# A change to a kernel

A Trainium2 kernel in Tile for eight cores. Each change is traced through the code before it is run; then its result is given, and at the end why.

## The kernel

This version passes the check below. Parts that the changes do not touch are left out, as marked.

~~~python
from contextlib import ExitStack
import ml_dtypes
import numpy as np
from concourse import mybir
BF = mybir.dt.bfloat16
FH = mybir.dt.float16
F32 = mybir.dt.float32
AF = mybir.ActivationFunctionType
ALU = mybir.AluOpType
AX = mybir.AxisListType
ET = mybir.EngineType
EXPSET = "natural_log_exp_and_others"
GELUSET = "gelu_and_others"
NEG = -1e30
LNS = 2.0 ** 24
# ... lines 16 to 44 left out
    for col in range(256):
# ... lines 46 to 61 left out
        self.alts, self.deps, self.ps, self.tbl, self.release = alts, deps, ps, tbl, release
class Graph:
    def __init__(self):
        self.ops = []
    def op(self, eng, cost, fn, deps=(), ps=(), tbl=None, release=0.0, alts=()):
# ... lines 67 to 69 left out
        for p in o.ps:
            p.users.append(o)
            p.id = p.users[0].id * 4 + o.ps.index(p) if len(p.users) == 1 else p.id
        self.ops.append(o)
        return o
def build(E):
    G = Graph()
    op = G.op
    def PB():
        return Ps("big")
    def PM():
        return Ps("sm")
    def big(p):
        return E.big[p.slot]
# ... lines 84 to 143 stand in the diff
        tl = []
        for qk in range(2):
            tq = []
            for a in range(2):
                col = 4 * qk + 2 * l
# ... lines 149 to 164 stand in the diff
        for a in range(2):
            def f(l=l, a=a):
                E.POOL.tensor_copy(
                    out=E.wqp[l][:].rearrange("p (g a) (h d) -> p g a h d", a=2, h=4)[:, :, a],
                    in_=E.wq[l][:, 0:1024].rearrange("p (g h a d) -> p g a h d", g=4, h=4, a=2)[:, :, a],
                )
            def f2(l=l, a=a):
                E.DVE.tensor_copy(
                    out=E.wqp[l][:].rearrange("p (g a) (h d) -> p g a h d", a=2, h=4)[:, :, a],
                    in_=E.wq[l][:, 0:1024].rearrange("p (g h a d) -> p g a h d", g=4, h=4, a=2)[:, :, a],
                )
            pl.append(op("POOL", 0.55, f, release=(4.4 if l == 0 else 11.0), alts=[("DVE", 0.26, f2)]))
# ... lines 177 to 183 stand in the diff
        def f(l=l, p=p):
            for a in range(2):
                for c in range(3):
                    o = sm(p)[0:114, 3 * a + c : 3 * a + c + 1]
                    E.PE.matmul(o, lhsT=E.w1[l][:, a, 114 * c : 114 * c + 114], rhs=E.lnbb[:, l : l + 1],
                                start=True, stop=False, skip_group_check=True)
                    E.PE.matmul(o, lhsT=E.b1raw[:, l, a, 114 * c : 114 * c + 114], rhs=E.onesrow[:, 0:1],
                                start=False, stop=True, skip_group_check=True)
        t = op("PE", 1.3, f, [o_vt], [p], release=10.0 + 4 * l)
        def f(l=l, p=p):
            E.DVE.tensor_copy(out=E.b1c[:, l].rearrange("p a c -> p (a c)"), in_=sm(p)[0:114, 0:6])
        b1c_o.append(op("DVE", 0.08, f, [t], [p]))
    xT_o, xb_o = [], []
    for s in range(2):
        def f(s=s):
            for i in (2 * s, 2 * s + 1):
                E.POOL.tensor_scalar(
# ... lines 201 to 207 stand in the diff
                E.PE.transpose(sm(p)[:, 128 * u : 128 * u + 128], E.xn[:, 2 * s + u, :], E.eyef[:])
        t = op("PE", 0.43, f, [a], [p], release=10.0)
        def f(s=s, p=p):
            E.ACT.activation(
                out=E.xT[s][:].rearrange("p (t u) -> p u t", u=2),
                in_=sm(p)[:, 0:256].rearrange("p (u t) -> p u t", u=2), func=AF.Copy,
            )
        def f2(s=s, p=p):
            E.DVE.tensor_copy(
                out=E.xT[s][:].rearrange("p (t u) -> p u t", u=2),
# ... lines 218 to 220 left out
        def f(s=s):
            E.POOL.tensor_copy(out=E.xb[s][:], in_=E.xT[s][:])
        def f2(s=s):
            E.ACT.activation(out=E.xb[s][:], in_=E.xT[s][:], func=AF.Copy)
        xb_o.append(op("POOL", 0.4, f, [xT_o[s]], alts=[("ACT", 0.31, f2)]))
    def f():
        E.POOL.tensor_copy(out=E.wdf[:], in_=E.wdec[:])
        E.POOL.tensor_copy(out=E.woh[:], in_=E.wout[:])
    o_wd = op("POOL", 0.7, f, release=12.0)
    p = PM()
    def f(p=p):
        for k in range(2):
            E.PE.transpose(sm(p, FH)[:, 128 * k : 128 * k + 128], E.woh[:, 128 * k : 128 * k + 128], E.eye)
    t = op("PE", 0.22, f, [o_wd], [p])
    def f(p=p):
        E.DVE.tensor_copy(out=E.wT[:].rearrange("p a b -> p (a b)"), in_=sm(p, FH)[:, 0:256])
    o_wT = op("DVE", 0.2, f, [t], [p])
    sts_o = []
    for s in range(2):
        p = PM()
        def f(s=s, p=p):
            for u in range(2):
                E.PE.transpose(sm(p, FH)[:, 128 * u : 128 * u + 128], E.xb[s][:, 128 * u : 128 * u + 128], E.eye)
        t = op("PE", 0.22, f, [xb_o[s]], [p])
        def f(s=s, p=p):
            E.DVE.tensor_copy(out=E.xnat[s][:].rearrange("p a b -> p (a b)"), in_=sm(p, FH)[:, 0:256])
        def f2(s=s, p=p):
            E.ACT.activation(out=E.xnat[s][:].rearrange("p a b -> p (a b)"), in_=sm(p, FH)[:, 0:256], func=AF.Copy)
        o_xn = op("DVE", 0.2, f, [t], [p], alts=[("ACT", 0.264, f2)])
        p = PM()
        def f(s=s, p=p):
            E.PE.matmul(sm(p)[:, 0:256], lhsT=E.wdf[:], rhs=E.xT[s][:], start=True, stop=True)
        t = op("PE", 0.85, f, [xT_o[s], o_wd], [p])
        def f(s=s, p=p):
            E.ACT.activation(out=E.qf[s][:], in_=sm(p)[:, 0:256], func=AF.Copy)
        def f2(s=s, p=p):
            E.DVE.tensor_copy(out=E.qf[s][:], in_=sm(p)[:, 0:256])
        t = op("ACT", 0.264, f, [t], [p], alts=[("DVE", 0.33, f2)])
        p = PM()
        def f(s=s, p=p):
            x, qf, ps = E.xT[s], E.qf[s], sm(p)
            kw = dict(skip_group_check=True)
# ... lines 263 to 270 left out
            def f(s=s, p=p, u=u, sl=sl):
                E.DVE.tensor_reduce(out=E.nm[s][:, u : u + 1], in_=sm(p)[:, sl], axis=AX.X, op=ALU.max, negate=True)
            m = op("DVE", 0.2 + 0.13 * u, f, [t], [p])
            def f(s=s, p=p, u=u, sl=sl):
                E.ACT.activation(out=E.pr[s][:, sl], in_=sm(p)[:, sl], func=AF.Exp, bias=E.nm[s][:, u : u + 1],
                                 accum_out=E.nm[s][:, 2 + u : 3 + u])
# ... lines 277 to 285 left out
        def f(s=s, p=p):
            for k in range(3):
                E.PE.transpose(sm(p, FH)[:, 128 * k : 128 * k + 128], E.pr[s][:, 128 * k : 128 * k + 128], E.eye)
        t = op("PE", 0.32, f, [t], [p])
        def f(s=s, p=p):
            E.DVE.tensor_copy(out=E.prT[s][:], in_=sm(p, FH)[:, 0:384])
        def f2(s=s, p=p):
            E.ACT.activation(out=E.prT[s][:], in_=sm(p, FH)[:, 0:384], func=AF.Copy)
        t = op("DVE", 0.27, f, [t], [p], alts=[("ACT", 0.37, f2)])
        p = PM()
        def f(s=s, p=p):
            pc, prT, kw = sm(p), E.prT[s], dict(skip_group_check=True)
# ... lines 298 to 301 left out
        def f(s=s, p=p):
            E.ACT.activation(out=E.cT[s][:], in_=sm(p)[:, 0:256], func=AF.Copy)
        def f2(s=s, p=p):
            E.DVE.tensor_copy(out=E.cT[s][:], in_=sm(p)[:, 0:256])
        t = op("ACT", 0.264, f, [t], [p], alts=[("DVE", 0.33, f2)])
        p = PM()
        def f(s=s, p=p):
            kw = dict(skip_group_check=True)
            for u in range(2):
                o = sm(p)[:, 128 * u : 128 * u + 128]
                E.PE.matmul(o, lhsT=E.xb[s][:, u:256:2], rhs=E.wT[:, 0, :], start=True, stop=False, **kw)
                E.PE.matmul(o, lhsT=E.cT[s][:, u:256:2], rhs=E.wT[:, 1, :], start=False, stop=False, **kw)
                E.PE.matmul(o, lhsT=E.onesrow[:, 0:128], rhs=E.brow[:, 0, :], start=False, stop=True, **kw)
        t = op("PE", 0.64, f, [t, o_wT, xb_o[s]], [p])
        def f(s=s, p=p):
            E.DVE.tensor_copy(out=E.so[s][:], in_=sm(p)[:, 0:256])
        def f2(s=s, p=p):
            E.ACT.activation(out=E.so[s][:], in_=sm(p)[:, 0:256], func=AF.Copy)
        t = op("DVE", 0.33, f, [t], [p], alts=[("ACT", 0.264, f2)])
        def f(s=s):
            E.ACT.activation(out=E.sts[s][:], in_=E.so[s][:], func=AF.Tanh)
# ... lines 323 to 331 stand in the diff
                def f(s=s, l=l, i=i, p=p):
                    for g in range(2):
# ... lines 334 to 340 stand in the diff
                    E.ACT.activation(
                        out=E.qk[s][:, i].rearrange("p g a t -> p (g a t)"),
                        in_=big(p)[:].rearrange("p g t -> p (g t)"), func=AF.Copy,
                    )
                def f2(s=s, i=i, p=p):
                    E.DVE.tensor_copy(
                        out=E.qk[s][:, i].rearrange("p g a t -> p (g a t)"), in_=big(p)[:].rearrange("p g t -> p (g t)")
                    )
                ev.append(op("ACT", 0.904, f, [t], [p], alts=[("DVE", 1.13, f2)]))
# ... lines 350 to 354 left out
                def fe(eng, s=s, i=i):
# ... lines 356 to 363 left out
            for u in range(2):
                p = PM()
                def f(s=s, l=l, u=u, p=p):
                    E.PE.matmul(sm(p), lhsT=E.hsA[s][:, 128 * u : 128 * u + 128], rhs=E.wq[l][:, 1024:1536],
                                start=True, stop=True)
                t = op("PE", 0.43, f, hs_o, [p])
                def f(s=s, u=u, p=p):
                    E.ACT.activation(
                        out=E.val[s][:, u, :, 0:64], in_=sm(p).rearrange("p (h d) -> p h d", h=8), func=AF.Copy
                    )
                def f2(s=s, u=u, p=p):
# ... lines 375 to 379 left out
            for half in range(2):
                def fe(eng, s=s, half=half):
# ... lines 382 to 384 left out
                    else:
                        getattr(E, eng).tensor_copy(out=E.vsw[s][r], in_=E.val[s][r, 1 - half])
                o_vsw.append(op("POOL", 0.56, lambda fe=fe: fe("POOL"), [vo[1 - half]], alts=[
                    ("DVE", 0.21, lambda fe=fe: fe("DVE")), ("ACT", 0.53, lambda fe=fe: fe("ACT"))]))
            p = PM()
            def f(s=s, p=p):
                for g in range(4):
                    for a in range(2):
                        E.PE.matmul(
                            sm(p)[32 * g : 32 * g + 32, 0:256], lhsT=E.B("blk"), rhs=E.sq[s][:, g, a, :],
                            start=(a == 0), stop=(a == 1), skip_group_check=True,
                        )
# ... lines 397 to 405 stand in the diff
            def f(s=s, p=p):
                for g in range(4):
                    E.PE.matmul(
                        big(p)[:, g // 2, 256 * (g % 2) : 256 * (g % 2) + 256],
                        lhsT=E.H("selr", 128 * g, 128 * g + 128), rhs=E.rb[s][:], start=True, stop=True,
                        skip_group_check=True,
                    )
            t = op("PE", 0.85, f, [t], [p])
            def f(s=s, p=p):
                E.ACT.activation(
                    out=E.rbc[s][:].rearrange("p g t -> p (g t)"), in_=big(p)[:].rearrange("p g t -> p (g t)"),
                    func=AF.Copy,
                )
            def f2(s=s, p=p):
                E.DVE.tensor_copy(
                    out=E.rbc[s][:].rearrange("p g t -> p (g t)"), in_=big(p)[:].rearrange("p g t -> p (g t)")
                )
            o_rbc = op("ACT", 0.904, f, [t], [p], alts=[("DVE", 1.13, f2)])
            mul = []
            for i in range(2):
                def f(s=s, l=l, i=i):
                    c_ = E.ctab[l][:, i].unsqueeze(1).broadcast_to([128, 2, 2, 256])
                    E.DVE.tensor_tensor(out=E.t1[s][:, i], in0=E.qk[s][:, i], in1=c_, op=ALU.mult)
                def f2(s=s, l=l, i=i):
                    c_ = E.ctab[l][:, i].unsqueeze(1).broadcast_to([128, 2, 2, 256])
                    E.POOL.tensor_tensor(out=E.t1[s][:, i], in0=E.qk[s][:, i], in1=c_, op=ALU.mult)
                a = op("DVE", 0.602, f, [ev[i], tabs[l][i][0], tabs[l][i][2]], alts=[("POOL", 2.13, f2)])
                def f(s=s, l=l, i=i):
                    s_ = E.stab[l][:, i].unsqueeze(1).broadcast_to([128, 2, 2, 256])
                    E.DVE.tensor_tensor(out=E.t2[s][:, i], in0=E.qk[s][:, i][:, :, ::-1, :], in1=s_, op=ALU.mult)
                def f2(s=s, l=l, i=i):
                    s_ = E.stab[l][:, i].unsqueeze(1).broadcast_to([128, 2, 2, 256])
                    E.POOL.tensor_tensor(out=E.t2[s][:, i], in0=E.qk[s][:, i][:, :, ::-1, :], in1=s_, op=ALU.mult)
                b = op("DVE", 0.602, f, [ev[i], tabs[l][i][1], tabs[l][i][3]], alts=[("POOL", 2.13, f2)])
                def f(s=s, i=i):
                    E.DVE.tensor_tensor(out=E.t1[s][:, i], in0=E.t1[s][:, i], in1=E.t2[s][:, i], op=ALU.add)
                def f2(s=s, i=i):
                    E.POOL.tensor_tensor(out=E.t1[s][:, i], in0=E.t1[s][:, i], in1=E.t2[s][:, i], op=ALU.add)
# ... lines 444 to 458 left out
            t0 = op("PE", 1.7, f, [o_rbc], pp)
# ... lines 460 to 490 left out
            for u in range(2):
                p = PB()
                def f(s=s, u=u, p=p):
                    pT, val, vsw, pb = E.pT[s], E.val[s], E.vsw[s], big(p)
                    kw = dict(start=True, stop=True, skip_group_check=True)
# ... lines 496 to 517 left out
                def f(s=s, u=u, p=pt):
                    pov = sm(p, FH).rearrange("p (c t) -> p c t", c=4)
                    for c in range(4):
                        E.PE.transpose(pov[:, c, 128 * u : 128 * u + 128], E.on[s][:, u, 128 * c : 128 * c + 128], E.eye)
                to.append(op("PE", 0.43, f, [t], [pt]))
            def f(s=s, p=pt):
                E.ACT.activation(out=E.oT[s][:].rearrange("p c t -> p (c t)"), in_=sm(p, FH), func=AF.Copy)
            def f2(s=s, p=pt):
                E.DVE.tensor_copy(out=E.oT[s][:].rearrange("p c t -> p (c t)"), in_=sm(p, FH))
            t = op("ACT", 0.904, f, to, [pt], alts=[("DVE", 1.13, f2)])
# ... lines 528 to 554 stand in the diff
            def f(s=s, p=p):
                E.PE.matmul(sm(p)[:, 256:512], lhsT=E.B("avg"), rhs=E.s2[s][:], start=True, stop=True, skip_group_check=True)
            t = op("PE", 0.22, f, [t], [p])
            def f(s=s, p=p):
                E.ACT.activation(out=E.rst[s][:], in_=sm(p)[:, 256:512], func=AF.Ln, bias=E.epsv[:, 0:1])
                E.ACT.activation(out=E.rst[s][:], in_=E.rst[s][:], func=AF.Exp, scale=-0.5)
            t = op("ACT", 0.82, f, [t], [p], tbl="E")
            def f(s=s, p=p):
                E.DVE.tensor_tensor(out=E.hn[s][:], in0=sm(p)[:, 0:256], in1=E.rst[s][:], op=ALU.mult)
# ... lines 564 to 572 left out
            hgo = []
            for c in range(3):
                def f(s=s, l=l, c=c, p=pg):
                    pbf = big(p)[:].rearrange("p b t -> p (b t)")
                    E.ACT.activation(out=E.gl[s][:, c], in_=pbf[0:114, 256 * c : 256 * c + 256], func=AF.Gelu,
                                     bias=E.b1c[:, l, 1, c : c + 1])
                t = op("ACT", 0.358, f, [tg, b1c_o[l]], [pg], tbl="G")
                def f(s=s, l=l, c=c, p=pa):
                    pbf = big(p)[:].rearrange("p b t -> p (b t)")
                    E.DVE.scalar_tensor_tensor(
                        out=E.hg[s][:, c], in0=pbf[0:114, 256 * c : 256 * c + 256], scalar=E.b1c[:, l, 0, c : c + 1],
                        in1=E.gl[s][:, c], op0=ALU.add, op1=ALU.mult,
                    )
                hgo.append(op("DVE", 0.396, f, [t, ta, b1c_o[l]], [pa]))
            if l == 0:
# ... lines 588 to 623 stand in the diff
                        for c in range(3):
                            E.PE.matmul(o, lhsT=E.hg[s][:, c, u:256:2], rhs=E.w2[1][:, c, :], start=False,
                                        stop=(c == 2), skip_group_check=True)
                t = op("PE", 0.64, f, hgo + [t0], [p])
                def f(s=s, p=p):
                    E.ACT.activation(out=E.th[s][:], in_=sm(p)[:, 0:256], func=AF.Tanh, scale=0.5)
                a = op("ACT", 0.264, f, [t], [p], tbl="G")
                def f(s=s, p=p):
                    E.DVE.scalar_tensor_tensor(out=E.gu[s][:], in0=sm(p)[:, 0:256], scalar=0.5, in1=E.sts[s][:],
                                               op0=ALU.mult, op1=ALU.mult)
                b = op("DVE", 0.335, f, [t, sts_o[s]], [p])
                def f(s=s):
                    E.DVE.tensor_tensor(out=E.gw[s][:], in0=E.gu[s][:], in1=E.xtok[:, s, :], op=ALU.add)
                c = op("DVE", 0.2, f, [b])
                def f(s=s):
                    E.DVE.tensor_tensor(out=E.gu[s][:], in0=E.gu[s][:], in1=E.th[s][:], op=ALU.mult)
                    E.DVE.tensor_tensor(out=E.mine[s][:], in0=E.gu[s][:], in1=E.gw[s][:], op=ALU.add)
                t = op("DVE", 0.5, f, [a, c])
                fin.append(op("POOL", 0.1, lambda s=s: E.send(s), [t]))
# ... lines 643 to 685 stand in the diff
    ACT, DVE, POOL, PE, SP = nc.scalar, nc.vector, nc.gpsimd, nc.tensor, nc.sync
    hid = ins["L0_attn_hidden_states"]
    wdec_d, wout_d, bout_d = ins["L0_attn_w_dec_attn"], ins["L0_attn_w_out"], ins["L0_attn_b_out"]
    wqkv_d, qs_d, ks_d = ins["L0_ffn_wqkv"], ins["L0_ffn_q_scale"], ins["L0_ffn_k_scale"]
    wo_d, lng_d, lnb_d = ins["L0_ffn_wo"], ins["L0_ffn_ln_g"], ins["L0_ffn_ln_b"]
    w1_d, b1_d, w2_d, b2_d = ins["L0_ffn_w1"], ins["L0_ffn_b1"], ins["L0_ffn_w2"], ins["L0_ffn_b2"]
# ... lines 692 to 699 left out
    offh, nh, ch_d = pack(["eye", "cen", "selr"], np.float16, "chc")
    offb, nb, cb_d = pack(["blk", "avg", "decm", "mm"], ml_dtypes.bfloat16, "cbc")
    rope_d = nc.inline_tensor(cc["rope"].astype(np.float16), name="ropec")
    eyef_d = nc.inline_tensor(cc["eye"].astype(np.float32), name="eyefc")
# ... lines 704 to 709 stand in the diff
        for p in o.ps:
            p.slot = PSLOT[p.id]
    with ExitStack() as es:
# ... lines 713 to 717 left out
        def T(shape, dt, name):
            t = cst.tile(shape, dt, name=name)
            setattr(E, name, t)
            return t
        def T2(shape, dt, name):
            ts = [cst.tile(shape, dt, name=f"{name}{s}") for s in range(2)]
            setattr(E, name, ts)
            return ts
        E.big = [psp.tile([128, 2, 512], F32, name=f"big{i}") for i in range(SLOTS["big"])]
        E.sm = [psp.tile([128, 512], F32, name=f"sm{i}") for i in range(SLOTS["sm"])]
# ... lines 728 to 736 left out
        T([128, 4, 256], FH, "rope")
        SP.dma_start(out=E.rope[:], in_=rope_d[:, :].rearrange("p (a t) -> p a t", a=4))
        T([8, 32], BF, "qraw")
        T([6, 128], BF, "lrow")
        T([1, 2, 2, 342], BF, "b1raw")
        T([1, 2, 128], BF, "brow")
        T2([128, 4, 128], BF, "wo")
        T2([128, 2, 342], BF, "w1")
        T2([114, 3, 128], BF, "w2")
        T([128, 128], BF, "wdec")
        T([128, 256], BF, "wout")
# ... lines 748 to 766 stand in the diff
            DVE.memset(E.w2[l][96:114, 2, :], 0.0)
        DVE.memset(E.onesrow[:], 1.0)
        for s in range(2):
            DVE.memset(E.hsA[s][64:128, 0:1], 0.0)
            DVE.memset(E.hsF[s][64:128, 0:1], 0.0)
            DVE.memset(E.val[s][:, :, :, 64:65], 1.0)
        POOL.dma_start(out=E.b1raw[:, :, :, 0:341], in_=b1_d.rearrange("(o l) (a f) -> o l a f", o=1, a=2))
        POOL.dma_start(out=E.brow[:, 0, :], in_=bout_d.rearrange("(o d) -> o d", o=1))
        POOL.dma_start(out=E.brow[:, 1, :], in_=b2_d[1:2, :])
        for l in range(2):
            if l == 1:
                SP.dma_start(out=E.wq[1][:], in_=wqkv_d[1])
            SP.dma_start(out=E.wo[l][:], in_=wo_d[l].rearrange("(c p) d -> p c d", p=128))
            SP.dma_start(out=E.w1[l][:, :, 0:341], in_=w1_d[l].rearrange("d (a f) -> d a f", a=2))
            SP.dma_start(out=E.w2[l][:, 0:2, :], in_=w2_d[l, 0:228].rearrange("(c p) d -> p c d", p=114))
            SP.dma_start(out=E.w2[l][0:113, 2, :], in_=w2_d[l, 228:341])
            if l == 0:
                SP.dma_start(out=E.eyef[:], in_=eyef_d[:, :])
                SP.dma_start(out=E.wdec[:], in_=wdec_d[:, :])
                SP.dma_start(out=E.wout[:], in_=wout_d[:, :])
        def H(k, a=0, b=None):
            lo, hi = offh[k]
            return ch[:, lo + a : (hi if b is None else lo + b)]
# ... lines 790 to 792 left out
        E.H, E.B, E.eye = H, B, H("eye")
        E.xt4 = E.xtok[:].rearrange("p s (u d) -> p (s u) d", u=2)
        T([128, 4, 6], F32, "stt")
        T([128, 4, 2], F32, "mv")
        T([128, 4], F32, "rs0")
# ... lines 798 to 804 stand in the diff
        T2([128, 2, 2, 256], FH, "stab")
        T2([128, 2, 342], FH, "w1g")
        T2([128, 8, 128], BF, "wqp")
        T([128, 128], F32, "wdf")
        T([128, 256], FH, "woh")
        T([128, 2, 128], FH, "wT")
        T([128, 4, 16], F32, "recs")
        for nm, shape, dt in (
            ("xT", [128, 256], F32), ("xb", [128, 256], FH), ("xnat", [128, 2, 128], FH), ("qf", [128, 256], F32),
            ("nm", [128, 4], F32), ("pr", [128, 384], FH), ("rc", [128, 2], F32), ("prT", [128, 384], FH),
            ("cT", [128, 256], FH), ("so", [128, 256], F32), ("sts", [128, 256], FH),
# ... lines 816 to 823 stand in the diff
            T2(shape, dt, nm)
        ov = out.rearrange("(r s) (p u) d -> p s r (u d)", r=8, u=2)
        box = {}
        def send(s):
            if not box:
                col = tc.collective(
                    replica_groups=[list(range(8))], shared_outs=[e[:] for e in E.every], sems=2
                )
                box["cm"], box["col"], box["n"] = col, col.__enter__(), []
            col = box["col"]
            col.remote_dma_broadcast_einops(
                E.every[s][:], E.mine[s][:], remote_sem=col.sems[s], repeat="R p f -> S p R f"
            )
            box["n"].append(s)
            if len(box["n"]) == 2:
                for k in box["n"]:
                    col.wait_inc(col.sems[k], 16, acquire=[E.every[k][:]])
                    SP.dma_start(out=ov[:, k], in_=E.every[k][:])
                box["cm"].__exit__(None, None, None)
        def warm(n, kind, slot):
# ... lines 844 to 846 left out
        E.send = send
# ... lines 848 to 857 left out
~~~

## The check

Each version is built for the chip and then run in the instruction-level simulator with its race detector on. The run must end, and the outputs must be finite and agree with the reference within bounds. A version can fail by a data race, a semaphore race, a deadlock, NaN or inf, wrong values, a read of memory that it has not written, or a refusal by the build. The simulator fills memory that was never written with NaN and refuses most reads of bytes that still belong to an earlier tile. Tile gives a tile its slot at its first write; tiles of one tag take their slots in the order in which the code first writes them, while other ready work may be reordered; a deadlock over slots is found when the kernel is built.

## Change 1, to the kernel above

~~~diff
--- before.py
+++ after.py
@@ -84,60 +84,69 @@
     def sm(p, dt=F32):
         t = E.sm[p.slot]
         return t[:] if dt == F32 else t[:].bitcast(dt)
-    def f():
-        for i in range(4):
-            E.DVE.bn_stats(out=E.stt[:, i, :], in_=E.xt4[:, i, :])
-        for i in range(4):
-            E.DVE.bn_aggr(out=E.mv[:, i, :], in_=E.stt[:, i, :])
-    o_bn = op("DVE", 1.15, f, release=2.3)
-    def f():
-        E.ACT.activation(out=E.rs0[:], in_=E.mv[:, :, 1], func=AF.Ln, bias=E.epsv[:, 0:1])
-        E.ACT.activation(out=E.rs0[:], in_=E.rs0[:], func=AF.Exp, scale=-0.5)
-    o_rs = op("ACT", 0.45, f, [o_bn], tbl="E")
-    xh_o, hs0 = [], []
+    def res(o, hs, up):
+        r = slice(64 * up, 64 * up + 64)
+        E.PE.matmul(o[r, 0:256], lhsT=E.eye[r, r], rhs=hs[r, up : 256 + up], start=False, stop=bool(up),
+                    skip_group_check=True)
+    xh_o, hs0, o_rs = [], [], []
     for s in range(2):
+        def f(s=s):
+            for i in (2 * s, 2 * s + 1):
+                E.DVE.bn_stats(out=E.stt[:, i, :], in_=E.xt4[:, i, :])
+            for i in (2 * s, 2 * s + 1):
+                E.DVE.bn_aggr(out=E.mv[:, i, :], in_=E.stt[:, i, :])
+        t = op("DVE", 0.56, f, release=2.3)
+        def f(s=s):
+            r = E.rs0[:, 2 * s : 2 * s + 2]
+            E.ACT.activation(out=r, in_=E.mv[:, 2 * s : 2 * s + 2, 1], func=AF.Ln, bias=E.epsv[:, 0:1])
+            E.ACT.activation(out=r, in_=r, func=AF.Exp, scale=-0.5)
+        o_rs.append(op("ACT", 0.45, f, [t], tbl="E"))
         def f(s=s):
             for i in (2 * s, 2 * s + 1):
                 E.DVE.tensor_scalar(
                     out=E.xh[:, i, :], in0=E.xt4[:, i, :], scalar1=E.mv[:, i, 0:1], scalar2=E.rs0[:, i : i + 1],
                     op0=ALU.subtract, op1=ALU.mult,
                 )
-        xh_o.append(op("DVE", 0.45, f, [o_rs]))
+        xh_o.append(op("DVE", 0.45, f, [o_rs[s]]))
         p = PM()
         def f(s=s, p=p):
             for u in range(2):
                 E.PE.transpose(sm(p, FH)[:, 128 * u : 128 * u + 128], E.xh[:, 2 * s + u, :], E.eye)
         t = op("PE", 0.22, f, [xh_o[s]], [p])
-        def f(s=s, p=p):
-            pv = sm(p, FH)[:, 0:256].rearrange("p (u t) -> p t u", u=2)
-            E.DVE.tensor_copy(out=E.hsA[s][0:64, :].rearrange("p (t u) -> p t u", u=2), in_=pv[0:64])
-        def f2(s=s, p=p):
-            pv = sm(p, FH)[:, 0:256].rearrange("p (u t) -> p t u", u=2)
-            E.ACT.activation(out=E.hsA[s][0:64, :].rearrange("p (t u) -> p t u", u=2), in_=pv[0:64], func=AF.Copy)
-        a = op("DVE", 0.33, f, [t], [p], alts=[("ACT", 0.27, f2)])
-        def f(s=s, p=p):
-            pv = sm(p, FH)[:, 0:256].rearrange("p (u t) -> p t u", u=2)
-            E.ACT.activation(out=E.hsA[s][64:128, 1:256:2], in_=pv[64:128, :, 0], func=AF.Copy)
-            E.ACT.activation(out=E.hsA[s][64:128, 2:256:2], in_=pv[64:128, 0:127, 1], func=AF.Copy)
-        def f2(s=s, p=p):
-            pv = sm(p, FH)[:, 0:256].rearrange("p (u t) -> p t u", u=2)
-            E.DVE.tensor_copy(out=E.hsA[s][64:128, 1:256:2], in_=pv[64:128, :, 0])
-            E.DVE.tensor_copy(out=E.hsA[s][64:128, 2:256:2], in_=pv[64:128, 0:127, 1])
-        b = op("ACT", 0.32, f, [t], [p], alts=[("DVE", 0.4, f2)])
-        hs0.append([a, b])
+        def fe(eng, up, s=s, p=p):
+            if up:
+                o = E.hsA[s][64:128, 1:257].rearrange("p (t u) -> p t u", u=2)
+            else:
+                o = E.hsA[s][0:64, 0:256].rearrange("p (t u) -> p t u", u=2)
+            i_ = sm(p, FH)[64 * up : 64 * up + 64, 0:256].rearrange("p (u t) -> p t u", u=2)
+            if eng == "ACT":
+                E.ACT.activation(out=o, in_=i_, func=AF.Copy)
+            else:
+                E.DVE.tensor_copy(out=o, in_=i_)
+        hs0.append([
+            op("DVE", 0.33, lambda fe=fe, up=up: fe("DVE", up), [t], [p], alts=[
+                ("ACT", 0.27, lambda fe=fe, up=up: fe("ACT", up))])
+            for up in range(2)
+        ])
     def f():
         E.DVE.tensor_copy(
             out=E.qrep[:].rearrange("p (h d) -> p h d", h=4), in_=E.qraw[:].unsqueeze(1).broadcast_to([8, 4, 32])
         )
-    o_qr = op("DVE", 0.1, f, release=6.5)
+    o_qr = op("DVE", 0.1, f, release=4.6)
     p = PM()
     def f(p=p):
         E.PE.matmul(sm(p)[:, 0:8], lhsT=E.qrep[:], rhs=E.eye[0:8, 0:8], start=True, stop=True, skip_group_check=True)
-        E.PE.matmul(sm(p)[:, 8:14], lhsT=E.lrow[:], rhs=E.eye[0:6, 0:6], start=True, stop=True, skip_group_check=True)
     t = op("PE", 0.1, f, [o_qr], [p])
     def f(p=p):
-        E.DVE.tensor_copy(out=E.vt[:, 0:14], in_=sm(p)[:, 0:14])
-        E.DVE.tensor_copy(out=E.lnbb[:], in_=E.vt[:, 10:12])
+        E.DVE.tensor_copy(out=E.vtq[:], in_=sm(p)[:, 0:8])
+    o_vtq = op("DVE", 0.08, f, [t], [p])
+    p = PM()
+    def f(p=p):
+        E.PE.matmul(sm(p)[:, 0:6], lhsT=E.lrow[:], rhs=E.eye[0:6, 0:6], start=True, stop=True, skip_group_check=True)
+    t = op("PE", 0.1, f, [], [p], release=7.0)
+    def f(p=p):
+        E.DVE.tensor_copy(out=E.vtl[:], in_=sm(p)[:, 0:6])
+        E.DVE.tensor_copy(out=E.lnbb[:], in_=E.vtl[:, 2:4])
     o_vt = op("DVE", 0.2, f, [t], [p])
     tabs, perm, w1g_o, b1c_o = [], [], [], []
     for l in range(2):
@@ -149,16 +158,16 @@
                 def f(l=l, qk=qk, a=a, col=col):
                     E.DVE.tensor_scalar(
                         out=E.ctab[l][:, qk, a, :], in0=E.rope[:, 2 * qk, :],
-                        scalar1=E.vt[:, col + a : col + a + 1], scalar2=None, op0=ALU.mult,
-                    )
-                tq.append(op("DVE", 0.196, f, [o_vt], release=5.5))
+                        scalar1=E.vtq[:, col + a : col + a + 1], scalar2=None, op0=ALU.mult,
+                    )
+                tq.append(op("DVE", 0.196, f, [o_vtq], release=5.5))
                 def f(l=l, qk=qk, a=a, col=col):
                     E.DVE.tensor_scalar(
                         out=E.stab[l][:, qk, a, :], in0=E.rope[:, 2 * qk + 1, :],
-                        scalar1=E.vt[:, col + 1 - a : col + 2 - a], scalar2=(-1.0 if a == 0 else 1.0),
+                        scalar1=E.vtq[:, col + 1 - a : col + 2 - a], scalar2=(-1.0 if a == 0 else 1.0),
                         op0=ALU.mult, op1=ALU.mult,
                     )
-                tq.append(op("DVE", 0.196, f, [o_vt], release=5.5))
+                tq.append(op("DVE", 0.196, f, [o_vtq], release=5.5))
             tl.append(tq)
         tabs.append(tl)
         pl = []
@@ -177,7 +186,7 @@
         perm.append(pl)
         def f(l=l):
             E.DVE.tensor_scalar(
-                out=E.w1g[l][:], in0=E.w1[l][:], scalar1=E.vt[:, 8 + l : 9 + l], scalar2=None, op0=ALU.mult
+                out=E.w1g[l][:], in0=E.w1[l][:], scalar1=E.vtl[:, l : l + 1], scalar2=None, op0=ALU.mult
             )
         w1g_o.append(op("DVE", 0.31, f, [o_vt], release=10.0 + 4 * l))
         p = PM()
@@ -201,7 +210,7 @@
                     out=E.xn[:, i, :], in0=E.xt4[:, i, :], scalar1=E.mv[:, i, 0:1], scalar2=E.rs0[:, i : i + 1],
                     op0=ALU.subtract, op1=ALU.mult,
                 )
-        a = op("POOL", 0.8, f, [o_rs])
+        a = op("POOL", 1.53, f, [o_rs[s]])
         p = PM()
         def f(s=s, p=p):
             for u in range(2):
@@ -323,9 +332,8 @@
         sts_o.append(op("ACT", 0.31, f, [t], tbl="G"))
     fin = []
     for s in range(2):
-        x_o, hs_o = xT_o[s], hs0[s]
+        hs_o = hs0[s]
         for l in range(2):
-            xin = "xT" if l == 0 else "x2"
             ev, sqo = [], []
             for i in range(2):
                 p = PB()
@@ -334,7 +342,7 @@
                         for a in range(2):
                             E.PE.matmul(
                                 big(p)[:, g, 256 * a : 256 * a + 256], lhsT=E.wqp[l][:, 2 * (2 * i + g) + a, :],
-                                rhs=E.hsA[s][:], start=(a == 0), stop=(a == 1), skip_group_check=True,
+                                rhs=E.hsA[s][:, 0:256], start=(a == 0), stop=(a == 1), skip_group_check=True,
                             )
                 t = op("PE", 0.85, f, hs_o + perm[l], [p])
                 def f(s=s, i=i, p=p):
@@ -397,9 +405,15 @@
             t = op("PE", 0.5, f, sqo, [p])
             def f(s=s, p=p):
                 E.DVE.tensor_scalar(out=E.r[s][:], in0=sm(p)[:, 0:256], scalar1=1e-24, scalar2=None, op0=ALU.max)
-            t = op("DVE", 0.33, f, [t], [p])
-            def f(s=s):
-                E.ACT.activation(out=E.r[s][:], in_=E.r[s][:], func=AF.Ln, scale=LNS)
+            def f2(s=s, l=l, p=p):
+                E.ACT.activation(out=E.r[s][:], in_=sm(p)[:, 0:256], func=AF.Relu, bias=E.epsv[:, 2:3])
+                E.relu.add((s, l))
+            t = op("DVE", 0.33, f, [t], [p], alts=[("ACT", 0.36, f2)])
+            def f(s=s, l=l):
+                if (s, l) in E.relu:
+                    E.ACT.activation(out=E.r[s][:], in_=E.r[s][:], func=AF.Ln, scale=LNS, bias=E.epsv[:, 3:4])
+                else:
+                    E.ACT.activation(out=E.r[s][:], in_=E.r[s][:], func=AF.Ln, scale=LNS)
                 E.ACT.activation(out=E.rb[s][:], in_=E.r[s][:], func=AF.Exp, scale=-0.5, bias=E.epsv[:, 1:2])
             t = op("ACT", 0.85, f, [t], tbl="E")
             p = PB()
@@ -528,27 +542,28 @@
             p = PM()
             def f(s=s, l=l, p=p):
                 for c in range(4):
-                    E.PE.matmul(sm(p)[:, 0:256], lhsT=E.wo[l][:, c, :], rhs=E.oT[s][:, c, :], start=(c == 0), stop=(c == 3))
-            t = op("PE", 0.85, f, [t], [p])
-            def f(s=s, p=p, xin=xin):
-                E.DVE.tensor_tensor(out=E.x1[s][:], in0=sm(p)[:, 0:256], in1=getattr(E, xin)[s][:], op=ALU.add)
-            o_x1 = op("DVE", 0.335, f, [t, x_o], [p])
-            def fe(eng, up, s=s):
-                o = E.hsF[s][64:128, 1:256] if up else E.hsF[s][0:64, :]
-                i_ = E.x1[s][64:128, 0:255] if up else E.x1[s][0:64, :]
+                    E.PE.matmul(sm(p)[:, 0:256], lhsT=E.wo[l][:, c, :], rhs=E.oT[s][:, c, :], start=(c == 0),
+                                stop=False, skip_group_check=True)
+                    if c == 0:
+                        res(sm(p), E.hsA[s], 0)
+                res(sm(p), E.hsA[s], 1)
+            t = op("PE", 1.2, f, [t] + hs_o, [p])
+            def fe(eng, up, s=s, p=p):
+                o = E.hsF[s][64:128, 1:257] if up else E.hsF[s][0:64, 0:256]
+                i_ = sm(p)[64 * up : 64 * up + 64, 0:256]
                 if eng == "ACT":
                     E.ACT.activation(out=o, in_=i_, func=AF.Copy)
                 else:
-                    getattr(E, eng).tensor_copy(out=o, in_=i_)
-            a, b = [
-                op("DVE", 0.2, lambda fe=fe, up=up: fe("DVE", up), [o_x1], alts=[
-                    ("ACT", 0.307, lambda fe=fe, up=up: fe("ACT", up)), ("POOL", 0.4, lambda fe=fe, up=up: fe("POOL", up))])
+                    E.DVE.tensor_copy(out=o, in_=i_)
+            hf = [
+                op("DVE", 0.331, lambda fe=fe, up=up: fe("DVE", up), [t], [p], alts=[
+                    ("ACT", 0.264, lambda fe=fe, up=up: fe("ACT", up))])
                 for up in range(2)
             ]
             p = PM()
             def f(s=s, p=p):
-                E.PE.matmul(sm(p)[:, 0:256], lhsT=E.H("cen"), rhs=E.hsF[s][:], start=True, stop=True, skip_group_check=True)
-            t = op("PE", 0.22, f, [a, b], [p])
+                E.PE.matmul(sm(p)[:, 0:256], lhsT=E.H("cen"), rhs=E.hsF[s][:, 0:256], start=True, stop=True, skip_group_check=True)
+            t = op("PE", 0.22, f, hf, [p])
             def f(s=s, p=p):
                 E.ACT.activation(out=E.s2[s][:], in_=sm(p)[:, 0:256], func=AF.Square)
             t = op("ACT", 0.264, f, [t], [p])
@@ -588,36 +603,39 @@
                 p = PM()
                 def f(s=s, l=l, p=p):
                     for c in range(3):
-                        E.PE.matmul(sm(p)[:, 0:256], lhsT=E.w2[l][:, c, :], rhs=E.hg[s][:, c, :], start=(c == 0), stop=(c == 2))
-                t = op("PE", 0.64, f, hgo, [p])
-                def f(s=s, l=l, p=p):
-                    E.DVE.scalar_tensor_tensor(
-                        out=E.x2[s][:], in0=sm(p)[:, 0:256], scalar=E.vt[:, 12 + l : 13 + l], in1=E.x1[s][:],
-                        op0=ALU.add, op1=ALU.add,
-                    )
-                x_o = op("DVE", 0.396, f, [t], [p])
-                def fe(eng, up, s=s):
-                    o = E.hsA[s][64:128, 1:256] if up else E.hsA[s][0:64, :]
-                    i_ = E.x2[s][64:128, 0:255] if up else E.x2[s][0:64, :]
+                        E.PE.matmul(sm(p)[:, 0:256], lhsT=E.w2[l][:, c, :], rhs=E.hg[s][:, c, :], start=(c == 0),
+                                    stop=False, skip_group_check=True)
+                        if c == 0:
+                            res(sm(p), E.hsF[s], 0)
+                    res(sm(p), E.hsF[s], 1)
+                t = op("PE", 1.0, f, hgo, [p])
+                def fe(eng, up, s=s, l=l, p=p):
+                    o = E.hsA[s][64:128, 1:257] if up else E.hsA[s][0:64, 0:256]
+                    i_ = sm(p)[64 * up : 64 * up + 64, 0:256]
+                    b = E.vtl[64 * up : 64 * up + 64, 4 + l : 5 + l]
                     if eng == "ACT":
-                        E.ACT.activation(out=o, in_=i_, func=AF.Copy)
+                        E.ACT.activation(out=o, in_=i_, func=AF.Identity, bias=b)
                     else:
-                        getattr(E, eng).tensor_copy(out=o, in_=i_)
-                a, b = [
-                    op("DVE", 0.2, lambda fe=fe, up=up: fe("DVE", up), [x_o], alts=[
-                        ("ACT", 0.307, lambda fe=fe, up=up: fe("ACT", up)), ("POOL", 0.4, lambda fe=fe, up=up: fe("POOL", up))])
+                        E.DVE.tensor_scalar(out=o, in0=i_, scalar1=b, scalar2=None, op0=ALU.add)
+                hs_o = [
+                    op("DVE", 0.331, lambda fe=fe, up=up: fe("DVE", up), [t], [p], alts=[
+                        ("ACT", 0.358, lambda fe=fe, up=up: fe("ACT", up))])
                     for up in range(2)
                 ]
-                hs_o = [a, b]
             else:
                 p = PM()
                 def f(s=s, p=p):
                     kw = dict(skip_group_check=True)
                     for u in range(2):
-                        o = sm(p)[:, 128 * u : 128 * u + 128]
-                        E.PE.matmul(o, lhsT=E.x1[s][:, u:256:2], rhs=E.eyef[:], start=(u == 0), stop=False, **kw)
-                        E.PE.matmul(o, lhsT=E.onesrow[:, 0:128], rhs=E.brow[:, 1, :], start=False, stop=False, **kw)
-                t0 = op("PE", 1.1, f, [o_x1], [p])
+                        E.PE.matmul(sm(p)[:, 128 * u : 128 * u + 64], lhsT=E.hsF[s][0:64, u:256:2],
+                                    rhs=E.eye[0:64, 0:64], start=(u == 0), stop=False, **kw)
+                    for u in range(2):
+                        E.PE.matmul(sm(p)[:, 128 * u : 128 * u + 128], lhsT=E.onesrow[:, 0:128], rhs=E.brow[:, 1, :],
+                                    start=False, stop=False, **kw)
+                    for u in range(2):
+                        E.PE.matmul(sm(p)[:, 128 * u + 64 : 128 * u + 128], lhsT=E.hsF[s][64:128, u + 1 : 257 : 2],
+                                    rhs=E.eye[64:128, 64:128], start=False, stop=False, **kw)
+                t0 = op("PE", 0.8, f, hf, [p])
                 def f(s=s, p=p):
                     for u in range(2):
                         o = sm(p)[:, 128 * u : 128 * u + 128]
@@ -643,43 +661,47 @@
     return G.ops
 SLOTS = {"big": 3, "sm": 2}
 ORDER = [
-    (0, 0), (1, 0), (2, 0), (21, 0), (6, 0), (3, 0), (22, 0), (4, 0), (5, 0), (7, 0), (43, 0), (9, 1), (8, 1), (87,
-    0), (39, 0), (204, 0), (10, 0), (88, 0), (84, 0), (205, 1), (11, 0), (92, 0), (89, 1), (85, 0), (12, 0), (19,
-    0), (86, 0), (207, 0), (17, 0), (20, 0), (30, 0), (18, 0), (208, 0), (15, 0), (201, 0), (13, 0), (106, 1), (93,
-    0), (101, 0), (96, 0), (202, 0), (16, 0), (206, 2), (203, 0), (14, 0), (97, 0), (35, 0), (223, 0), (98, 0),
-    (213, 0), (47, 0), (105, 0), (94, 2), (214, 0), (219, 1), (99, 0), (107, 0), (215, 0), (102, 0), (100, 0), (222,
-    0), (216, 0), (90, 0), (103, 0), (218, 1), (209, 0), (91, 0), (109, 0), (108, 0), (210, 0), (104, 0), (212, 2),
-    (40, 0), (224, 0), (217, 0), (110, 0), (34, 0), (41, 1), (211, 0), (220, 0), (44, 0), (112, 0), (24, 0), (42,
-    0), (221, 0), (111, 0), (226, 0), (25, 0), (225, 0), (31, 0), (45, 0), (23, 0), (227, 0), (46, 0), (95, 1), (32,
-    0), (36, 0), (33, 0), (113, 0), (229, 0), (50, 0), (52, 0), (51, 0), (114, 0), (228, 0), (116, 0), (117, 0),
-    (115, 0), (53, 0), (230, 0), (231, 0), (118, 0), (233, 0), (119, 0), (234, 0), (232, 0), (120, 0), (235, 0),
-    (121, 0), (236, 0), (122, 0), (123, 2), (29, 0), (28, 0), (124, 0), (237, 0), (125, 0), (126, 0), (238, 0),
-    (127, 0), (239, 0), (240, 2), (241, 0), (128, 0), (242, 0), (27, 0), (26, 0), (243, 0), (129, 0), (244, 0),
-    (130, 0), (37, 0), (245, 0), (246, 0), (38, 0), (69, 0), (133, 0), (248, 0), (54, 0), (134, 0), (135, 0), (252,
-    0), (131, 0), (55, 0), (136, 0), (250, 0), (247, 0), (70, 0), (132, 0), (249, 0), (137, 0), (253, 0), (251, 0),
-    (56, 0), (138, 0), (139, 0), (254, 0), (140, 0), (144, 0), (255, 0), (141, 0), (257, 0), (146, 0), (256, 0),
-    (145, 1), (264, 0), (261, 0), (142, 0), (162, 0), (258, 0), (163, 1), (262, 0), (143, 2), (259, 0), (279, 0),
-    (280, 0), (260, 0), (164, 1), (263, 2), (265, 0), (159, 0), (270, 0), (271, 0), (158, 1), (281, 0), (272, 0),
-    (153, 0), (154, 0), (276, 0), (155, 0), (273, 0), (275, 0), (266, 0), (274, 0), (160, 1), (156, 0), (277, 0),
-    (157, 0), (283, 0), (282, 0), (278, 0), (267, 0), (269, 0), (165, 0), (268, 2), (147, 0), (284, 0), (161, 0),
-    (148, 0), (152, 1), (149, 0), (286, 0), (57, 0), (58, 0), (166, 0), (285, 0), (59, 0), (150, 1), (167, 0), (151,
-    1), (287, 0), (169, 0), (71, 0), (288, 0), (168, 0), (290, 0), (74, 0), (289, 0), (291, 0), (75, 0), (170, 0),
-    (173, 0), (171, 0), (292, 0), (293, 0), (174, 0), (72, 0), (172, 0), (175, 0), (73, 0), (176, 0), (76, 0), (294,
-    0), (295, 0), (77, 0), (297, 0), (177, 0), (296, 0), (78, 1), (298, 0), (178, 0), (299, 0), (179, 0), (67, 0),
-    (180, 0), (300, 0), (68, 0), (301, 0), (181, 0), (182, 0), (302, 0), (183, 0), (304, 0), (184, 0), (79, 0),
-    (303, 0), (80, 1), (185, 0), (60, 0), (186, 0), (61, 0), (62, 0), (311, 0), (305, 0), (63, 1), (188, 0), (306,
-    0), (48, 0), (307, 0), (49, 0), (309, 0), (308, 0), (81, 0), (192, 0), (310, 0), (187, 0), (82, 1), (190, 0),
-    (312, 0), (193, 0), (83, 0), (64, 0), (191, 0), (313, 0), (314, 0), (65, 1), (189, 0), (194, 0), (66, 0), (315,
-    0), (316, 0), (195, 0), (317, 0), (196, 0), (197, 0), (198, 0), (199, 0), (200, 0)
+    (0, 0), (6, 0), (1, 0), (7, 0), (2, 0), (43, 0), ('warm', 13, 'big', 0), (3, 0), (26, 1), (4, 1), (8, 0), (5,
+    1), (25, 1), (47, 0), ('warm', 2, 'big', 0), (9, 0), (94, 0), (11, 1), (10, 0), (91, 0), (95, 0), (12, 0), (205,
+    0), (92, 0), (99, 0), (13, 0), (202, 0), (14, 0), (18, 0), (206, 0), (15, 0), (35, 0), (96, 0), (93, 1), (22,
+    0), (36, 0), (19, 0), (23, 0), (203, 0), (207, 2), (21, 0), (97, 0), (88, 0), (31, 0), (223, 0), (109, 1), (210,
+    0), (89, 0), (204, 2), (98, 1), (17, 0), (211, 0), (105, 0), (90, 0), ('warm', 4, 'big', 0), (214, 0), (219, 0),
+    (38, 0), (215, 1), (212, 0), (20, 0), (220, 0), (216, 0), ('warm', 2, 'big', 0), (100, 0), (51, 0), (106, 0),
+    (39, 0), (101, 1), ('warm', 1, 'big', 0), (217, 0), (24, 0), (102, 0), (224, 0), (221, 1), (44, 0), (107, 0),
+    (218, 0), ('warm', 1, 'big', 1), (103, 0), (225, 0), (104, 0), (227, 0), (226, 0), (110, 1), (222, 0), (45, 0),
+    (46, 1), (108, 0), (208, 0), (228, 0), (209, 0), (16, 0), (27, 0), (28, 0), (111, 0), (230, 0), (56, 0), (29,
+    0), (213, 2), (112, 0), (113, 0), (229, 0), (57, 1), (40, 0), (32, 0), (114, 0), (33, 0), (30, 0), (34, 0), (37,
+    0), (234, 0), (116, 0), (48, 0), (235, 0), (58, 0), (115, 0), (231, 0), (61, 0), (49, 0), (232, 0), (120, 0),
+    (62, 0), (50, 0), (236, 0), (121, 0), (233, 0), (117, 0), (237, 0), (59, 0), (118, 0), (60, 0), ('warm', 2,
+    'big', 0), (122, 0), (119, 0), (63, 0), (238, 0), (123, 0), (240, 0), (239, 1), ('warm', 1, 'big', 0), (124, 0),
+    (241, 0), (126, 0), (242, 0), (125, 0), ('warm', 1, 'big', 0), (243, 0), (127, 0), (128, 0), (244, 0), ('warm',
+    1, 'big', 0), (129, 0), (130, 0), (245, 0), ('warm', 3, 'big', 0), (246, 0), (131, 0), (247, 0), (132, 0), (73,
+    0), (52, 0), (248, 0), (74, 1), (138, 0), (249, 0), (75, 0), (250, 0), (53, 0), (134, 0), (251, 0), (252, 0),
+    (41, 0), (76, 0), (136, 0), (253, 0), (42, 0), (78, 0), (254, 0), (77, 0), (133, 0), (256, 0), (255, 1), (79,
+    0), (135, 0), (257, 0), (137, 0), (260, 0), (139, 0), (258, 0), (80, 0), (140, 0), (261, 0), (263, 0), (275, 1),
+    (141, 0), (274, 0), (142, 1), (264, 0), (262, 2), ('warm', 3, 'big', 0), (143, 0), (259, 0), (279, 0), (146, 0),
+    (276, 0), (149, 0), (144, 0), (269, 0), (278, 0), (147, 0), (270, 0), (145, 1), (280, 0), ('warm', 3, 'big', 2),
+    (151, 0), (271, 0), (148, 2), (165, 0), (152, 0), ('warm', 3, 'big', 2), (272, 0), (150, 0), (161, 0), (153, 0),
+    (155, 0), (273, 0), (265, 0), (154, 1), (164, 1), (156, 0), (81, 0), (157, 0), (277, 0), (282, 0), (281, 0),
+    (266, 0), (158, 0), (82, 0), (267, 2), (166, 0), (283, 0), (159, 0), (268, 1), (160, 0), (71, 0), (64, 0), (285,
+    0), (72, 0), (167, 0), (83, 0), (84, 0), (65, 0), (168, 0), (284, 0), (162, 0), (163, 0), (286, 0), (169, 0),
+    (287, 0), (85, 0), (171, 0), (289, 0), (86, 0), (288, 0), (290, 0), (170, 0), (54, 0), (291, 0), (55, 1), (175,
+    0), (292, 0), (66, 0), (172, 0), (176, 0), (67, 0), (293, 0), (173, 0), (177, 0), (295, 1), (174, 0), (294, 1),
+    (178, 1), (296, 0), (297, 0), ('warm', 1, 'big', 0), (298, 0), (179, 0), (299, 0), (180, 0), (181, 1), (300, 0),
+    ('warm', 1, 'big', 0), (182, 0), (195, 0), (183, 0), (184, 0), (302, 0), (185, 0), (301, 0), (186, 0), ('warm',
+    2, 'big', 1), (187, 0), (68, 0), (303, 0), (307, 0), (69, 0), (305, 0), (308, 0), (87, 0), (188, 0), (306, 0),
+    (191, 0), (309, 0), (304, 0), (189, 0), (193, 0), (192, 0), (310, 0), (70, 0), (190, 0), (312, 0), (311, 0),
+    (194, 0), (313, 0), ('warm', 3, 'big', 1), (196, 0), (314, 0), (197, 0), (198, 0), (315, 0), (199, 0), (200, 0),
+    (201, 0)
 ]
 PSLOT = {
-    12: 0, 28: 1, 44: 0, 96: 0, 148: 0, 160: 0, 176: 1, 192: 0, 200: 0, 208: 1, 216: 0, 240: 1, 248: 0, 256: 0, 268:
-    0, 276: 1, 284: 0, 308: 1, 316: 1, 324: 0, 336: 2, 348: 0, 360: 0, 368: 1, 384: 0, 396: 0, 436: 2, 437: 0, 452:
-    2, 460: 0, 464: 0, 480: 0, 496: 0, 516: 0, 520: 2, 548: 1, 564: 2, 576: 1, 588: 1, 596: 1, 612: 1, 624: 1, 664:
-    1, 665: 2, 680: 0, 688: 1, 692: 1, 708: 0, 724: 0, 744: 1, 748: 0, 776: 1, 804: 2, 816: 1, 828: 0, 836: 1, 852:
-    1, 864: 1, 904: 1, 905: 0, 920: 2, 928: 1, 932: 1, 948: 1, 964: 1, 984: 1, 988: 0, 1016: 1, 1032: 1, 1044: 0,
-    1056: 1, 1064: 1, 1080: 1, 1092: 2, 1132: 0, 1133: 2, 1148: 0, 1156: 1, 1160: 2, 1176: 0, 1192: 1, 1212: 0,
-    1216: 2, 1244: 1
+    12: 0, 36: 1, 52: 1, 60: 0, 112: 0, 164: 0, 176: 1, 192: 0, 208: 0, 216: 1, 224: 1, 232: 1, 256: 1, 264: 1, 272:
+    1, 284: 0, 292: 1, 300: 1, 324: 1, 332: 0, 340: 1, 352: 1, 364: 0, 376: 0, 384: 1, 400: 1, 412: 2, 452: 2, 453:
+    0, 468: 2, 476: 0, 480: 1, 496: 0, 508: 0, 528: 2, 532: 0, 560: 0, 572: 0, 584: 1, 596: 0, 604: 1, 620: 1, 632:
+    2, 672: 2, 673: 0, 688: 1, 696: 1, 700: 0, 716: 1, 728: 1, 748: 1, 752: 0, 780: 0, 808: 2, 820: 1, 832: 1, 840:
+    1, 856: 1, 868: 0, 908: 1, 909: 0, 924: 0, 932: 0, 936: 1, 952: 1, 964: 1, 984: 0, 988: 1, 1016: 0, 1028: 2,
+    1040: 1, 1052: 1, 1060: 0, 1076: 1, 1088: 2, 1128: 1, 1129: 0, 1144: 1, 1152: 0, 1156: 1, 1172: 0, 1184: 0,
+    1204: 0, 1208: 2, 1236: 1
 }
 def kernel(tc, ins, outs):
     nc = tc.nc
@@ -704,6 +726,7 @@
     class Env:
         pass
     E = Env()
+    E.relu = set()
     E.ACT, E.DVE, E.POOL, E.PE, E.SP = ACT, DVE, POOL, PE, SP
     ops = build(E)
     for o in ops:
@@ -748,19 +771,21 @@
         T([128, 128], F32, "eyef")
         POOL.dma_start(out=E.qraw[0:4, :], in_=qs_d.rearrange("l (a d) -> (l a) d", a=2))
         POOL.dma_start(out=E.qraw[4:8, :], in_=ks_d.rearrange("l (a d) -> (l a) d", a=2))
-        POOL.dma_start(out=E.lrow[0:2, :], in_=lng_d[:, :])
-        POOL.dma_start(out=E.lrow[2:4, :], in_=lnb_d[:, :])
-        POOL.dma_start(out=E.lrow[4:6, :], in_=b2_d[:, :])
-        T([128, 2], F32, "epsv")
+        ACT.dma_start(out=E.lrow[0:2, :], in_=lng_d[:, :])
+        ACT.dma_start(out=E.lrow[2:4, :], in_=lnb_d[:, :])
+        ACT.dma_start(out=E.lrow[4:6, :], in_=b2_d[:, :])
+        T([128, 4], F32, "epsv")
         T([1, 256], BF, "onesrow")
-        T2([128, 256], FH, "hsA")
-        T2([128, 256], FH, "hsF")
+        T2([128, 257], FH, "hsA")
+        T2([128, 257], FH, "hsF")
         T2([128, 2, 8, 65], FH, "val")
         T2([128, 8, 65], FH, "vsw")
         T([128, 512], FH, "wz")
         DVE.memset(E.wz[:], 0.0)
         DVE.memset(E.epsv[:, 0:1], 1e-5)
         DVE.memset(E.epsv[:, 1:2], HALF_LN_LNS)
+        DVE.memset(E.epsv[:, 2:3], -1e-24)
+        DVE.memset(E.epsv[:, 3:4], LNS * 1e-24)
         DVE.memset(E.b1raw[:], 0.0)
         for l in range(2):
             DVE.memset(E.w1[l][:, :, 341:342], 0.0)
@@ -798,7 +823,8 @@
         T([128, 4, 128], FH, "xh")
         T([128, 4, 128], F32, "xn")
         T([8, 128], BF, "qrep")
-        T([128, 16], F32, "vt")
+        T([128, 8], F32, "vtq")
+        T([128, 6], F32, "vtl")
         T([128, 2], BF, "lnbb")
         T([114, 2, 2, 3], F32, "b1c")
         T2([128, 2, 2, 256], FH, "ctab")
@@ -816,8 +842,7 @@
             ("qk", [128, 2, 2, 2, 256], FH), ("sq", [128, 4, 2, 256], BF), ("r", [128, 256], F32),
             ("rb", [128, 256], FH), ("rbc", [128, 4, 256], FH), ("t1", [128, 2, 2, 2, 256], FH),
             ("t2", [128, 2, 2, 2, 256], FH), ("qkr", [128, 2, 2, 2, 256], FH), ("pT", [128, 4, 2, 256], BF),
-            ("on", [128, 2, 512], FH), ("oT", [128, 4, 256], FH), ("x1", [128, 256], F32), ("x2", [128, 256], F32),
-            ("s2", [128, 256], BF), ("rst", [128, 256], F32), ("hn", [128, 256], FH), ("gl", [114, 3, 256], FH),
+            ("on", [128, 2, 512], FH), ("oT", [128, 4, 256], FH), ("s2", [128, 256], BF), ("rst", [128, 256], F32), ("hn", [128, 256], FH), ("gl", [114, 3, 256], FH),
             ("hg", [114, 3, 256], FH), ("th", [128, 256], FH), ("gu", [128, 256], FH), ("gw", [128, 256], FH),
             ("mine", [128, 256], BF), ("every", [128, 8, 256], BF),
         ):
~~~

### Trace

1. Hunks in order.
- `res` added: a K=64, M=64 identity matmul into rows 64*up onward of an `sm` bank.
- bn_stats, Ln/Exp and `o_rs` split per `s`; the shifted copies into `hsA` become two `fe` ops.
- `vt` splits into `vtq` [128,8] and `vtl` [128,6]; readers in `ctab`, `stab`, `w1g`, `lnbb` renamed.
- `xn` takes `o_rs[s]`; the projection rhs becomes `hsA[s][:, 0:256]`.
- The clamp gets an ACT alternative, with `E.relu` and `epsv` columns 2 and 3.
- `x1` and `x2` removed; the residual is accumulated in PSUM from `hsA`/`hsF`, and `hsF`/`hsA` are filled directly from PSUM.
- Layer 1's `t0` rebuilt from `hsF` halves.
- New `ORDER` and `PSLOT`, with warm entries.
- `lrow` loads move to ACT; `hsA`/`hsF` grow to 257 columns.

2. Does the layout still hold x unshifted? The upper rows go to `E.hsA[s][64:128, 1:257].rearrange("p (t u) -> p t u", u=2)`, so token 2t+u lands in column 1+2t+u. Token 0 is in column 1, token 128 in 129, token 255 in 256. The lower rows put token k in column k. The projection reads 0:256: lower token k, upper token k-1, with column 0 zeroed by `DVE.memset(E.hsA[s][64:128, 0:1], 0.0)`. `res` reads `hs[r, up : 256 + up]`: 0:256 below and 1:257 above, both unshifted. The only unwritten cells are rows 0:64 of column 256. `res` stops at 256 on those rows, and the `cen`, `val` and projection reads end at 256, so no printed read reaches them.

3. Does the accumulation in the `wo` bank keep its sums? c=0 with start=True writes [128, 0:256] and sets the bits on all four quadrants. `res(...,0)` with start=False adds on rows 0-63; c=1 to 3 add on all rows; `res(...,1)` adds on 64-127. No second start occurs. The lower rows never receive a stop, but the Trainium skill's PSUM page says last_mm behaves as 0x0 on hardware, and each call carries `skip_group_check=True`. The `w2` bank is the same with c=0..2.

4. Can two row tiles collide in one bank? The PSUM page says TensorE writes from different row tiles of one tiling mode into one bank × quadrant collide. The two `res` calls write rows 0-63 and 64-127, different quadrants, and full-row matmuls stand between them. In `t0` it is closer: K=64 on rows 0-63 and K=64 on rows 64-127 both write all 128 partitions of one bank. Between them stand two K=1 `onesrow` matmuls, a different tile shape from the K=64 pair. The skill's measured error is for tiles of one mode, and no adjacent pair here is two different row tiles of one size. The K=1 to upper-K=64 neighbours remain a residual risk, since the skill does not say how a change of mode is handled.

5. `t0` values. Lower u=0 starts and clears the bank, writing columns 0:64; u=1 finds clear bits at 128:192 and overwrites. `onesrow` then adds on 0:64 and overwrites 64:128, likewise for u=1. The upper pair adds on 64:128 and 192:256 from `hsF[s][64:128, u + 1 : 257 : 2]`: columns 1,3..255 for u=0 and 2,4..256 for u=1, 128 each. Those are tokens 0,2.. and 1,3.., matching the `hg` slices u:256:2. Each `hsF` and `eye` pair starts on the same partition, 0 or 64, and is fp16 on both sides.

6. Are the renamed statistics right? `lrow` rows are g 0:2, b 2:4, b2 4:6. `vtl[:, l]` is g, `vtl[:, 2:4]` is b, `vtl[..., 4+l]` is b2. `vtq` holds eight columns and col+a peaks at 7. Counting ops, 14 writes `vtq` and 16 writes `vtl`. `ORDER` has 14 before 18, 35 and the other table ops; 16 comes directly before 27 and 28, and well before 141. No reader precedes its writer.

7. Do the op numbers match `PSLOT`? Ops 0-11 are the two norm groups, 12-16 scales, 17-42 tables, 43-50 `xT`, 51-53 weights, 54-87 the `sts` chains, then 88-142 (s=0,l=0), 143-201 (l=1), 202-315 for s=1. Keys 12, 36, 52, 60 are ops 3, 9, 13, 15; 496 is op 124 (`wo`), 508 is 127 (`cen`), 560 is 140 (`w2`), 780 is 195 (`t0`). All agree.

8. Can a fixed bank be overwritten before its last reader is emitted? sm slot 0: 3,4,5; 94,95; 15 through 16; 28,29; 48,49; 233,236,237; 122,119,123; 124. `ORDER` closes each before the next opens. sm slot 1: 9,11,10; 13,14; 96,97; 210,211; 214,215; 100,101; 44,45; 208,209; 56,57; 58 to 62; 238. These are in order too. Sampled later groups behave alike.

9. Do warms hit a live bank? The 13 on big 0 precede 91. The four after op 90 follow 92 and 93, and 217 opens slot 0 only later. The three on big 2 after 280 and after 152 fall after 258 and 259, and before 272 and 158. The three on big 1 after 186 precede 187. The body of `warm` is left out, but it takes `(n, kind, slot)` as the entries do.

10. Is the Relu form equal to the clamp? relu(x-1e-24), then Ln(LNS*r + LNS*1e-24), equals Ln(LNS*max(x,1e-24)). `epsv` is widened to 4 and all columns are memset. `E.relu = set()` precedes emission; op 101 alternative 1 adds (0,0) before 102 is emitted, and 215 before 216. A zero input gives a positive Ln argument, so no inf.

11. New operands. `Identity` with a [64,1] bias at partition 64 reads PSUM at 64. The POOL alternatives were dropped where the source became PSUM, as GpSimd cannot read PSUM. DVE and ACT reading one bank (ops 180 and 181) use different quadrants, 0-63 against 64-127.

12. Does `ACT.dma_start` into the BF `lrow` cast? A cast during DMA is for GpSimd only, per the Trainium skill's DMA page. The input dtypes are not printed. The weights already load by SP into BF tiles without a cast, which suggests bf16 inputs, but it does not prove it for `lng_d`, `lnb_d` and `b2_d`. This stays open as a build risk.

13. Precision: the residual is now rounded to fp16 from f32. The values are layer-normed and feed fp16 matmuls already, so the added error is near 2^-11 relative, below the bf16 output rounding.

14. Weighing: no certain fault appears. The open points are the `lrow` dtype and the K=1 to K=64 row tiles in `t0`. The riskiest new access is the upper residual read up to column 256, closed by the write `E.hsA[s][64:128, 1:257]` and its `hsF` twin. The forecast is a pass.

Verdict before the run: it passes the check (chance of passing: 85 in 100).

### Result

The version failed with a data race.

~~~text
concourse.bass_interp.WorkerRaceCondition: Worker process crashed during simulation: 1 (exit code 1), 2 (exit code 1), 3 (exit code 1), 4 (exit code 1), 5 (exit code 1), 6 (exit code 1), 7 (exit code 1), 8 (exit code 1)
Worker 1 raised bass_rust.PsumBankConflict: PSUM bank conflict (core 0): PE WRITE(sm0_105) and the earlier PE WRITE(sm0_105) both use PSUM bank 6, partitions 0-31, and nothing orders them: the earlier instruction is PE instruction #1296 and engine PE is only synchronized with PE instructions through #1288. PSUM collision: two Tensor Engine matmuls from different row tiles (stationary operands at SBUF partitions 0 and 64, tiling mode 64x128) write the same PSUM bank quadrant (partitions 0-127 and 0-127) without ordering. The PE array runs different row tiles of one tiling mode concurrently; on  [cut]
Prior Instruction I-1146 :  PE Matmult out=[dt.float32@sm0_105_set+128:[[512, 128], [1, 64]]] in=[dt.float16@ch_110_set:[[768, 64], [1, 64]], dt.float16@hsF0_141_set+1:[[257, 64], [2, 128]]] start_tensor_calc=False stop_tensor_calc=False tile_size=(64, 128) tile_position=(0, 0) ldweights=False  layer=timed_kernel
Current Instruction I-1149 :  PE Matmult out=[dt.float32@sm0_105_set+64:[[512, 128], [1, 64]]] in=[dt.float16@ch_110_set+49216:[[768, 64], [1, 64]], dt.float16@hsF0_141_set+16449:[[257, 64], [2, 128]]] start_tensor_calc=False stop_tensor_calc=False tile_size=(64, 128) tile_position=(64, 0) ldweights=False  layer=timed_kernel
Prior Instruction Traceback:
File "kernel.py", line 882, in kernel
o.alts[e[1]][2]()
File "kernel.py", line 630, in f
E.PE.matmul(sm(p)[:, 128 * u : 128 * u + 64], lhsT=E.hsF[s][0:64, u:256:2],
~~~

## Trying a fix

Both instructions belong to `t0`. Prior I-1146 is the lower matmul for u=1 (output +128, `hsF0` +1, tile position (0, 0)). Current I-1149 is the upper one for u=0: output +64, `hsF0` offset 64*257+1 = 16449, tile position (64, 0). Both are 64x128 tiles over partitions 0-127 of bank 6. The change split the residual into these K=64 halves. Step 4 saw the pair but trusted the two `onesrow` matmuls between them, which did not order the pair for the race detector. The repair must leave one row tile: K=128 with `eye` columns 0:64 or 64:128, whose other half is zero. The upper form also reads rows 0:64 of column 256, so `hsF` needs a zero there. The `res` pairs write separate quadrants, 0-63 and 64-127, and need no mending.

~~~diff
--- before.py
+++ after.py
@@ -628,12 +628,12 @@
                     kw = dict(skip_group_check=True)
                     for u in range(2):
-                        E.PE.matmul(sm(p)[:, 128 * u : 128 * u + 64], lhsT=E.hsF[s][0:64, u:256:2],
-                                    rhs=E.eye[0:64, 0:64], start=(u == 0), stop=False, **kw)
+                        E.PE.matmul(sm(p)[:, 128 * u : 128 * u + 64], lhsT=E.hsF[s][:, u:256:2],
+                                    rhs=E.eye[:, 0:64], start=(u == 0), stop=False, **kw)
                     for u in range(2):
                         E.PE.matmul(sm(p)[:, 128 * u : 128 * u + 128], lhsT=E.onesrow[:, 0:128], rhs=E.brow[:, 1, :],
                                     start=False, stop=False, **kw)
                     for u in range(2):
-                        E.PE.matmul(sm(p)[:, 128 * u + 64 : 128 * u + 128], lhsT=E.hsF[s][64:128, u + 1 : 257 : 2],
-                                    rhs=E.eye[64:128, 64:128], start=False, stop=False, **kw)
+                        E.PE.matmul(sm(p)[:, 128 * u + 64 : 128 * u + 128], lhsT=E.hsF[s][:, u + 1 : 257 : 2],
+                                    rhs=E.eye[:, 64:128], start=False, stop=False, **kw)
                 t0 = op("PE", 0.8, f, hf, [p])
                 def f(s=s, p=p):
@@ -795,4 +795,5 @@
             DVE.memset(E.hsA[s][64:128, 0:1], 0.0)
             DVE.memset(E.hsF[s][64:128, 0:1], 0.0)
+            DVE.memset(E.hsF[s][0:64, 256:257], 0.0)
             DVE.memset(E.val[s][:, :, :, 64:65], 1.0)
         POOL.dma_start(out=E.b1raw[:, :, :, 0:341], in_=b1_d.rearrange("(o l) (a f) -> o l a f", o=1, a=2))
~~~

No K=64 tile is left in `t0`; its K=128 and K=1 matmuls resemble the mix in the `so` projection. The added products are finite values times zero, and the memset fills the only unwritten cells, so no NaN enters. Space and PSUM slots are unchanged. The failing run had already passed the `res` matmuls of the first half. What remains is a later fault hidden by this one, in the second half or the sends, or a value bound. Chance of passing: 86 in 100.

The patched version passed the check.

The run bears out the fault and the cure, though not on a chip. All of `t0` is now K=128 or K=1, so no pair of 64-row tiles remains there; the residual matmuls now also contract over zero rows of `eye`, and their split into halves by row is given up. "The repair must leave one row tile" is too strong: a PSUM tile for each row tile is another way. The three edits ran together, so none is proven alone.

## Why change 1 failed

The rule is on the Trainium skill's PSUM page: different row tiles of one tiling mode may not write one bank and quadrant at the same time, and software must synchronise them. Before the change `t0` contracted `E.x1[s][:, u:256:2]` over all 128 rows, so queue order was enough. For different row tiles of one tiling mode that write one bank and quadrant at the same time, that page measured error 1004 at four or more fp32 columns per matmul; the run does not show that this pair, with the K=1 matmuls in between, does so on a chip.

The trace in hindsight. Step 4 went wrong. It found the two K=64 groups writing "all 128 partitions of one bank" and then said "no adjacent pair here is two different row tiles of one size". Adjacency was assumed to be the test. Tile gives two TensorE writes to one bank queue order only, which is enough except across row tiles. The TensorE page has tiles in different row groups running concurrently. Nothing cited lets a K=1 matmul in between act as a wait, so the printed `t0` was enough to forecast the failure.

Step 4's closing of `res` by quadrants holds: the patched version keeps `res` as it was and passes. Step 14 listed the K=1 to K=64 neighbours as open, which is the wrong pair, and its "no certain fault appears" and its forecast fall with step 4. Step 9 miscounts one entry: after 186 there are two warms on big 1, not three, which does not change its conclusion. Step 2's unwritten cells did no harm in the failing version, but those of `hsF` become live under the patched version's full-height read, hence its memset. The `lrow` dtype worry of step 12 did not come true: the patched version keeps the same `ACT.dma_start` loads. Step 13 calls the residual values layer-normed, but only the first `hsA` is: `hsF` and layer 1's `hsA` hold residual sums. The patched run only shows that the fp16 rounding stays within the bounds of the check.

To carry over. When a change splits a contraction into operands at different start partitions, check that no two different row tiles of one tiling mode write the same PSUM bank quadrant without a wait; queue order and disjoint columns do not order them, and the two K=1 matmuls in between did not do so here.
